# A change to a kernel

A Trainium2 kernel in Tile. Each change is traced through the code before it is run; then its result is given, and at the end why.

## The inputs

The reference program's inputs, by name, type and shape:

~~~text
x: float32 [16, 64, 256]
ctx_768: float32 [16, 1024, 192]
L0_xattn_Wq: float32 [256, 256]
L0_xattn_bq: float32 [256]
L0_xattn_Wk: float32 [256, 192]
L0_xattn_bk: float32 [256]
L0_xattn_Wv: float32 [256, 192]
L0_xattn_bv: float32 [256]
L0_attn_w_qkv: float32 [256, 768]
L0_attn_ln_w: float32 [256]
L0_attn_w_proj: float32 [256, 256]
L0_ffn_gate_w: float32 [8, 256]
L0_ffn_w1: float32 [8, 256, 704]
L0_ffn_w2: float32 [8, 704, 256]
L0_ffn_w3: float32 [8, 256, 704]
L0_ffn_sw1: float32 [256, 384]
L0_ffn_sw2: float32 [384, 256]
L0_ffn_sw3: float32 [256, 384]
L1_xattn_Wq: float32 [256, 256]
L1_xattn_bq: float32 [256]
L1_xattn_Wkv: float32 [512, 192]
L1_xattn_bkv: float32 [512]
L1_xattn_Wo: float32 [256, 256]
L1_xattn_bo: float32 [256]
L1_attn_attention_mask: int32 [4, 512]
L1_attn_ln_attn_g: float32 [256]
L1_attn_ln_attn_b: float32 [256]
L1_attn_Wq: float32 [256, 256]
L1_attn_bq: float32 [256]
L1_attn_Wk: float32 [256, 256]
L1_attn_bk: float32 [256]
L1_attn_Wv: float32 [256, 256]
L1_attn_bv: float32 [256]
L1_attn_ln_conv_g: float32 [256]
L1_attn_ln_conv_b: float32 [256]
L1_attn_conv_w: float32 [256, 64, 4]
L1_attn_conv_b: float32 [256]
L1_attn_ln_boom_g: float32 [256]
L1_attn_ln_boom_b: float32 [256]
L1_attn_Wb: float32 [1024, 256]
L1_attn_bb: float32 [1024]
L1_attn_Wu: float32 [256, 1024]
L1_attn_bu: float32 [256]
L1_ffn_router_W: float32 [256, 8]
L1_ffn_router_b: float32 [8]
L1_ffn_W1: float32 [8, 256, 1024]
L1_ffn_b1: float32 [8, 1024]
L1_ffn_W2: float32 [8, 1024, 256]
L1_ffn_b2: float32 [8, 256]
L2_xattn_Wq: float32 [256, 512]
L2_xattn_Wk: float32 [192, 512]
L2_xattn_Wv: float32 [192, 512]
L2_xattn_Wo: float32 [512, 256]
L2_xattn_bo: float32 [256]
L2_attn_theta_log: float32 [128]
L2_attn_nu_log: float32 [128]
L2_attn_gamma_log: float32 [128]
L2_attn_B_re: float32 [128, 256]
L2_attn_B_im: float32 [128, 256]
L2_attn_C_re: float32 [256, 128]
L2_attn_C_im: float32 [256, 128]
L2_attn_D: float32 [256]
L2_ffn_Wg: float32 [256, 8]
L2_ffn_bg: float32 [8]
L2_ffn_W1: float32 [8, 256, 1024]
L2_ffn_W2: float32 [8, 256, 1024]
L2_ffn_W3: float32 [8, 1024, 256]
L3_xattn_Wq: float32 [256, 512]
L3_xattn_Wk: float32 [192, 512]
L3_xattn_Wv: float32 [192, 512]
L3_xattn_Wo: float32 [512, 256]
L3_xattn_bo: float32 [256]
L3_attn_in_proj_w: float32 [256, 1024]
L3_attn_conv_w: float32 [512, 1, 3]
L3_attn_conv_b: float32 [512]
L3_attn_x_proj_w: float32 [512, 544]
L3_attn_dt_proj_w: float32 [512, 512]
L3_attn_dt_proj_b: float32 [512]
L3_attn_out_proj_w: float32 [512, 256]
L3_attn_A_log: float32 [512, 16]
L3_attn_D_param: float32 [512]
L3_ffn_k0: bool [512, 1024]
L3_ffn_k1: bool [1024, 1024]
L3_ffn_k2: bool [1024, 256]
L3_ffn_s0: float32 []
L3_ffn_s1: float32 []
L3_ffn_s2: float32 []
~~~

## The kernel

This version passes the check below. Parts that the changes do not touch are left out, as marked.

~~~python
from contextlib import ExitStack, nullcontext
from types import SimpleNamespace
import numpy as np
import concourse.bass as bass
import concourse.tile as tile
from concourse import mybir
from concourse.masks import make_causal_mask, make_identity, make_upper_triangular
F32 = mybir.dt.float32
I32 = mybir.dt.int32
U8 = mybir.dt.uint8
AF = mybir.ActivationFunctionType
ALU = mybir.AluOpType
AX = mybir.AxisListType
PSUM = bass.MemoryType.PSUM
B, S, D = 16, 64, 256
T = B * S
NT = T // 128
KEYS, CD = 1024, 192
HC = CD // 2
NK = KEYS // 128
E = 8
# ... lines 22 to 32 left out
CHUNK = 256
NC = T // CHUNK
class Net:
# ... lines 36 to 70 left out
        at = VEC_AT[name] + n
# ... lines 72 to 76 left out
    def pack(self, ahead=True):
        k = self.at
        self.at += 1
        self.start_pack(k)
        if ahead:
            self.start_pack(k + 1)
        return self.loaded.pop(k)
# ... lines 84 to 86 left out
    def carve(self, rows, *shape):
        n = int(np.prod(shape))
        v = self.ring_tile[:rows, self.ring_at : self.ring_at + n]
        self.ring_at += n
        assert self.ring_at <= RING
        if len(shape) == 2:
            v = v.rearrange("p (a b) -> p a b", b=shape[1])
        elif len(shape) == 3:
            v = v.rearrange("p (a b c) -> p a b c", b=shape[1], c=shape[2])
        return v
    def load(self, name, n=None):
        src = self.a[name] if n is None else self.a[name][n]
        w = self.carve(*src.shape)
        self.nc.sync.dma_start(w, src)
        return w
    def load_row(self, name):
        src = self.a[name]
        w = self.carve(1, src.shape[-1])
        self.nc.sync.dma_start(w, src)
        return w
    def load_ctx_weights(self, name, row):
        w = self.carve(HC + 1, 2, self.a[name].shape[-1])
# ... lines 109 to 147 left out
    def more_ctx(self, pool):
        for _ in range(2):
            n = len(self.ctx)
            cT = pool.tile([128, 2, KEYS], F32, name=f"ctxT{n}")
            self.nc.gpsimd.memset(cT[HC : HC + 1, 1, :], 1.0)
            ck = pool.tile([128, NK, CD], F32, name=f"ctx{n}")
            self.ctxT.append(cT)
            self.ctx.append(ck)
    def fetch_ctx(self, b, tokens=True):
        nc = self.nc
        n = self.ctx_n % len(self.ctx)
        self.ctx_n += 1
        cT, ck = self.ctxT[n], self.ctx[n]
        nc.sync.dma_start(
            cT[:HC], self.a["ctxT"][b].rearrange("(c p) k -> p c k", p=HC)
        )
        if tokens:
            nc.sync.dma_start(ck, self.a["ctx"][b])
        return cT, ck
# ... lines 167 to 170 left out
        self.nc.vector.tensor_reduce(nmx, sc, AX.X, ALU.max, negate=True)
        p = self.lp.tile([128, KEYS], F32, tag="p", bufs=2, name="p")
        self.nc.scalar.activation(p, sc, AF.Exp, bias=nmx, accum_out=sums)
        return p
    def keys_first(self, p, between=lambda: None):
        pT = self.lp.tile([128, NK, 128], F32, tag="pT", bufs=self.n_pT, name="pT")
        for g in range(2):
            ps = self.room_t([128, 4, 128])
            for u in range(4):
                at = (g * 4 + u) * 128
                self.nc.tensor.transpose(ps[:, u, :], p[:, at : at + 128], self.ident)
            if g or self.spare_dve:
                self.nc.scalar.copy(pT[:, 4 * g : 4 * g + 4, :], ps)
            else:
                self.nc.vector.tensor_copy(pT[:, 0:4, :], ps)
            if not g:
                between()
        return pT
    def averages(self, o, sums):
        r = self.small.tile([128, 1], F32, name="av_r")
        self.nc.vector.reciprocal(r, sums)
        on = self.lp.tile([128, CD + 1], F32, tag="on", bufs=2, name="on")
        self.nc.gpsimd.memset(on[:, CD:], 1.0)
        self.nc.vector.tensor_scalar(on[:, :CD], o, r, None, ALU.mult)
        return on
    def staggered(self, first, second, items):
        held = None
        for x in items:
            got = (x, first(x))
            if held is not None:
                second(*held)
            held = got
        second(*held)
    def pack_L0_first(self):
        self.slot()
# ... lines 206 to 221 stand in the diff
        self.spare_dve = True
        self.tag, self.tag_bufs = "t", 2
        self.hid_tag, self.hid_bufs = "pT", self.n_pT
        self.more_ctx(self.lp)
        self.norm_x()
        hT = self.hT
        def fetch(i):
            got = [self.fetch_ctx(2 * i + par, tokens=False) for par in range(2)]
            for par, (_, ck) in enumerate(got):
                nc.sync.dma_start(ck, self.a["ctx"][2 * i + par])
            return got
        with self.tc.manual_schedule(engines={mybir.EngineType.PE}):
            qT = self.act.tile([128, 2, T], F32, tag="htok", name="qT")
            for half in range(2):
                cols = bass.ts(half, 512)
                for o in range(2):
                    ps = self.misc([128, 512])
                    self.mm(ps, [(wq[:, c, o * 128 : (o + 1) * 128], hT[:, c, cols]) for c in range(2)])
                    nc.vector.tensor_scalar(
                        qT[:, o, cols], ps, self.col("L0x_bq", o), D**-0.5, ALU.add, ALU.mult
                    )
            qp = self.lp.tile([HC + 1, 2, T], F32, name="qp")
            for half in range(2):
                cols = bass.ts(half, 512)
                for ch in range(2):
                    rows = HC + ch
                    ps = self.misc([rows, 512])
                    self.mm(ps, [(wk[:, o, ch * HC : ch * HC + rows], qT[:, o, cols]) for o in range(2)])
                    self.evict(qp[:rows, ch, cols], ps)
            ctxs = {i: fetch(i) for i in range(2)}
            wqkv, wproj = self.load("L0a_wqkv"), self.load("L0a_wproj")
            attn = self.causal_attention(wqkv, wproj)
            def scores(i):
                ctx = ctxs.pop(i) if i in ctxs else fetch(i)
                if i == 2:
                    self.gate_w = self.load("L0f_gateT")
                    self.shared = tuple(self.load(f"L0f_{n}") for n in ("sw1", "sw3", "sw2"))
                sc = self.lps.tile([128, KEYS], F32, tag="sc", bufs=2, name="sc")
                for kh in range(2):
                    keys = bass.ts(kh, 512)
                    for ch in range(2):
                        for par in range(2):
                            b = 2 * i + par
                            nc.tensor.matmul(
                                sc[64 * par : 64 * par + 64, keys], qp[: HC + ch, ch, b * S : (b + 1) * S],
                                ctx[par][0][: HC + ch, ch, keys], start=ch == 0, stop=ch == 1,
                            )
                    if not kh:
                        attn.go()
                sums = self.one_sum()
                return ctx, sums, self.exp_rows(sc, sums)
            def averaged(i, ctx, sums, pT):
                o = self.misc([128, CD])
                for t in range(NK):
                    for par in range(2):
                        nc.tensor.matmul(
# ... lines 278 to 285 stand in the diff
                nc.tensor.transpose(ps[:HC, 0, :], on[:, :HC], self.ident)
                nc.tensor.transpose(ps[: HC + 1, 1, :], on[:, HC:], self.ident)
                onT = self.lp.tile([HC + 1, 2, 128], F32, tag="onT", bufs=2, name="onT")
                nc.vector.tensor_copy(onT[:HC, 0, :], ps[:HC, 0, :])
                nc.scalar.copy(onT[: HC + 1, 1, :], ps[: HC + 1, 1, :])
                return onT
            def output(i, onT):
                po = self.misc([128, D])
                self.mm(po, [(onT[: HC + ch, ch, :], wv[: HC + ch, ch, :]) for ch in range(2)])
                self.add_to_x(i, po)
# ... lines 296 to 309 stand in the diff
                attn.go()
# ... lines 311 to 319 stand in the diff
                    while k == 2 and attn.turned < NC:
                        yield
                    yield from self.shared_part(k)
            shared = parts()
            while attn.go():
                next(shared, None)
            for _ in shared:
                pass
        self.spare_dve, self.sb = False, None
    def pack_heads64(self, l):
        self.slot()
        wq, wkT, wv, wo = (self.load(f"{l}x_{n}") for n in ("Wq", "WkT", "Wv", "Wo"))
        bo = self.carve(128, D)
        self.nc.sync.dma_start(bo, self.a[f"{l}x_bo"][0].partition_broadcast(128))
        wv0, wv1 = (v.rearrange("p (n d) -> p n d", d=64) for v in (wv[:, :512], wv[:, 512:]))
        rooms = self.carve(40, 4, 128), self.carve(128, 4, 128), self.carve(128, 4, 128)
        return wq, wkT, wv0, wv1, wo, bo, rooms, (self.carve(128, 4, D), self.carve(128, 8, 64))
    def fetch_cut_ctx(self, b, tokens=True):
        nc = self.nc
        n = self.ctx_n % len(self.ctx)
        self.ctx_n += 1
        cT = self.ctxT[n].rearrange("p c k -> p (c k)")
        ck = self.ctx[n]
        src = self.a["ctxT"][b]
        nc.sync.dma_start(cT[:, :KEYS], src[:128])
        for kh in range(2):
            nc.sync.dma_start(cT[64 * kh : 64 * kh + 64, KEYS : KEYS + 512], src[128:, bass.ts(kh, 512)])
        if tokens:
            nc.sync.dma_start(ck, self.a["ctx"][b])
        return cT, ck
    def heads64(
        self, large=None, breathe=lambda place: None, finished=lambda i: None, first=lambda: None
    ):
        nc = self.nc
        wq, wkT, wv0, wv1, wo, bo, (sels, rb, vT), self.spent = self.pack()
        large = large or self.misc
        qpT, hT = {}, {}
        nc.gpsimd.iota(
            sels.rearrange("p h (r d) -> p h r d", r=2), pattern=[[1, 4], [32, 2], [0, 64]], base=0,
# ... lines 359 to 374 left out
        def queries(i):
# ... lines 376 to 382 left out
            qpT[i] = qT, [
                [self.lp.tile([128, 8, S], F32, tag=f"qp{n}", bufs=3, name=f"qp{n}") for _ in range(2)]
                for n in range(2)
            ]
        def with_keys(i, n):
            qT, qp = qpT[i]
            ps = [large([128, 4, 2, S]) for _ in range(2)]
# ... lines 390 to 401 left out
        def scores(i, par, g, sums, ctx, between):
            qp = qpT[i][1]
            sc = [self.lps.tile([128, KEYS], F32, tag="sc", bufs=2, name="sc") for _ in range(2)]
            for n in range(2):
                if n and between is not None:
                    with_keys(*between)
                for u in range(2):
                    h = 4 * g + 2 * u
                    for kh in range(2):
                        rows = slice(64 * kh, 64 * kh + 64) if n else slice(0, 128)
                        at = slice(KEYS, KEYS + 512) if n else bass.ts(kh, 512)
                        nc.tensor.matmul(
                            sc[u][:, bass.ts(kh, 512)],
                            qp[n][par][rows, h : h + 2, :].rearrange("p h q -> p (h q)"), ctx[0][rows, at],
# ... lines 416 to 431 left out
        def averages(x, pT, ck, onT):
# ... lines 433 to 438 left out
            for t in range(NK):
                for r in range(2):
                    cols = slice(64 * r, 64 * r + 64)
                    nc.tensor.matmul(
                        o2[cols, :].rearrange("p (u q) -> p u q", u=2), ck[:, t, 128:], pT[:, t, :, cols],
                        start=t == 0, stop=t == NK - 1,
                    )
            for t in range(NK):
                nc.tensor.matmul(
                    o, ck[:, t, :128], pT[:, t].rearrange("p u q -> p (u q)"), start=t == 0, stop=t == NK - 1
# ... lines 449 to 469 left out
        def values(onT):
            ps = [self.misc([128, 2, 128]) for _ in range(2)]
# ... lines 472 to 490 left out
        with self.tc.manual_schedule(engines={mybir.EngineType.PE}):
# ... lines 492 to 499 left out
            for k in range(len(steps) + 2):
                now = due = None
                if k < len(steps):
# ... lines 503 to 509 left out
                    if not g:
                        ctx = self.fetch_cut_ctx(2 * i + par)
                    now = {"x": x, "ctx": ctx, "onT": onT, "sums": sums}
                due, tile = tile, None
                breathe(0)
                if one is not None:
                    pT = self.lp.tile([128, NK, 2, 128], F32, tag="pT", bufs=1, name="pT")
# ... lines 517 to 525 left out
                if now is not None:
                    between = (i + 1, g) if par and i + 1 < NT else None
                    now["p"] = scores(*x, sums, ctx, between)
                breathe(3)
                if due is not None:
                    values(due["onT"])
                if one is not None:
                    averages(one["x"], pT, one["ctx"][1], one["onT"])
                if due is not None:
                    output(due["x"][0])
                    finished(due["x"][0])
                if one is not None and one["x"][1:] == (1, 1):
                    tile = one
                if now is not None and (par, g) == (0, 1):
                    if i + 2 < NT:
                        normalized(i + 2)
                    if i + 1 < NT:
                        queries(i + 1)
                one = now
    def pair_masks(self, pool=None):
        nc = self.nc
        pool = pool or self.lp
        of = pool.tile([8, 2, 128], I32, name="of")
        nc.gpsimd.iota(of, pattern=[[128, 2], [1, 128]], base=0, channel_multiplier=0)
        nc.vector.tensor_scalar(of, of, 4, None, ALU.logical_shift_right)
        mine = pool.tile([8, 2], F32, name="mine")
        sel = pool.tile([8, 2, 2, 128], F32, name="sel")
        head = sel[:, 1]
        nc.vector.tensor_copy(head, of)
        for h in range(2):
            nc.vector.tensor_scalar(mine[:, h : h + 1], self.lane[:8], 2.0, float(h), ALU.mult, ALU.add)
            nc.vector.tensor_scalar(sel[:, h], head, mine[:, h : h + 1], None, ALU.is_equal)
        own = pool.tile([128, 2], F32, name="own")
        nc.vector.tensor_scalar(own, self.pair4, 4.0, None, ALU.mult)
# ... lines 560 to 568 stand in the diff
                lw[:, c, :], self.pair4, self.col("L0a_lnw", c), self.col("L0a_lnw", c), ALU.mult, ALU.mult
            )
        sel, own = self.pair_masks(sb)
        self.routed = self.route_setup(2)
        def normalized(i, o):
            x = self.xs[:, i, :]
            mv, rs = self.norm_tile(x, 1e-5)
# ... lines 576 to 584 stand in the diff
            yield
            hT = sb.tile([128, 2, 128], F32, tag="hTs", bufs=3, name="hTs")
            self.evict(hT, self.transposed(o))
            yield
            yield
            ps = self.misc([128, 2, D])
            self.mm(ps.rearrange("p a b -> p (a b)"), [(hT[:, c, :], wqkv[:, c, :512]) for c in range(2)])
            sq = sb.tile([128, D], F32, tag="sq", bufs=3, name="sq")
            ss = self.small.tile([128, 2], F32, name="ss")
            for j in range(2):
                nc.scalar.activation(sq, ps[:, j, :], AF.Square, accum_out=ss[:, j : j + 1])
            nc.vector.tensor_scalar(ss, ss, 1.0 / D, 1e-6, ALU.mult, ALU.add)
            rr = self.small.tile([128, 2], F32, name="rr")
            nc.gpsimd.tensor_tensor(rr, ss, self.nhalf.to_broadcast([128, 2]), ALU.pow)
            nc.vector.tensor_tensor(qk, ps, rr.unsqueeze(2).to_broadcast([128, 2, D]), ALU.mult)
            pv = self.misc([128, D])
            self.mm(pv, [(hT[:, c, :], wqkv[:, c, 512:]) for c in range(2)])
            nc.scalar.copy(v, pv)
            for _ in range(3):
                yield
            pt = self.lps.tile([128, 2, 2, 128], F32, tag="t", bufs=2, name="pt")
            for j in range(2):
                for c in range(2):
                    nc.tensor.transpose(pt[:, j, c, :], qk[:, j, c * 128 : (c + 1) * 128], self.ident)
            for c in range(2):
                nc.vector.tensor_tensor(
                    qs[:, c], pt[:, 0, c, :].rearrange("p (b s) -> p b s", s=S).unsqueeze(2).to_broadcast([128, 2, 2, S]),
                    lw[:, c, :].unsqueeze(1).unsqueeze(3).to_broadcast([128, 2, 2, S]), ALU.mult,
                )
            nc.scalar.copy(kT, pt[:, 1])
            yield
            yield
            sc = [self.lps.tile([128, 2, 512], F32, tag="sc", bufs=2, name="sc") for _ in range(2)]
            for c in range(2):
                for b in range(2):
                    for j in range(4):
                        rows = slice(32 * j, 32 * j + 32)
                        at = (2 * c + b) * S
                        self.mm(
                            sc[j // 2][:, j % 2, at : at + S],
                            [(qs[rows, c, b].rearrange("p h q -> p (h q)"), kT[rows, c, b * S : (b + 1) * S])],
                        )
            sums = sb.tile([128, 2, 8], F32, tag="sums", bufs=3, name="sums")
            for jp in range(2):
# ... lines 629 to 637 left out
                nc.scalar.activation(p16[:, jp], sm, AF.Exp)
                nc.vector.tensor_reduce(sums[:, jp], p16[:, jp], AX.X, ALU.add)
            for _ in range(3):
                yield
            for jp in range(2):
                ps = self.lps.tile([128, 4, 128], F32, tag="t", bufs=2, name="pt")
                for n in range(4):
                    nc.tensor.transpose(
                        ps[:, n, :], p16[:, jp, 2 * n : 2 * n + 2].rearrange("p b k -> p (b k)"), self.ident
                    )
                self.evict(p16T[jp], ps)
# ... lines 649 to 651 left out
                r.rearrange("p b (c j) -> p j c b", j=4), sums.rearrange("p jp (u c b) -> p (jp u) c b", c=2, b=2)
            )
            yield
            pr = self.misc([8, 2, 128])
            for b in range(2):
                nc.tensor.transpose(pr[:, b, :], r[:, b, :], self.ident)
            rT = sb.tile([8, 2, 128], F32, tag="rT", bufs=3, name="rT")
            nc.scalar.copy(rT, pr)
            o = self.lps.tile([128, 2, 512], F32, tag="sc", bufs=2, name="o")
            for c in range(2):
                for par in range(2):
                    rows = slice(64 * par, 64 * par + 64)
                    for j in range(4):
                        n = 4 * c + j
                        nc.tensor.matmul(
                            o[32 * j : 32 * j + 32, par, c * 128 : c * 128 + 128],
                            v[rows, 32 * n : 32 * n + 32], p16T[j // 2][rows, 2 * (j % 2) + c, :], start=True, stop=True,
                        )
            o = o[:, :, : 4 * S].rearrange("p r (c n) -> p r c n", c=2)
            ym = sb.tile([128, 2, 2, S], F32, tag="ym", bufs=3, name="ym")
            nc.vector.tensor_scalar(ym, o[:, :, :, :S], own[:, 0:1], None, ALU.mult)
            for par in range(2):
                nc.vector.scalar_tensor_tensor(
                    ym[:, par], o[:, par, :, S:], own[:, 1:2], ym[:, par], ALU.mult, ALU.add
                )
            yield
            ps = self.misc([128, 2, 2, S])
            for c in range(2):
                self.mm(ps[:, c], [(sel[:, h, c, :], rT[:, :, 64 * h : 64 * h + 64]) for h in range(2)])
            yT = sb.tile([128, 2, 2, S], F32, tag="yT", bufs=3, name="yT")
            nc.vector.tensor_tensor(
                yT.rearrange("p c r q -> p r c q"), ym, ps.rearrange("p c r q -> p r c q"), ALU.mult
            )
            yield
            yield
# ... lines 687 to 692 stand in the diff
        def routing(g):
            if not g:
                self.htok = self.act.tile([128, NT, D], F32, tag="htok", name="htok")
                self.hT = self.act.tile([128, 2, T], F32, tag="hT", name="hT")
            for t in range(2):
                i = 2 * g + t
                normalized(i, self.htok[:, i, :])
                self.keep_row(i)
            for _ in range(2):
                yield
            for t in range(2):
                i = 2 * g + t
                cols = slice(i * 128, (i + 1) * 128)
                self.evict(self.hT[:, :, cols], self.transposed(self.htok[:, i, :]))
                yield
            ps = self.misc([128, 2, E])
            for t in range(2):
                cols = slice((2 * g + t) * 128, (2 * g + t + 1) * 128)
                self.mm(ps[:, t, :], [(self.hT[:, c, cols], self.gate_w[:, c, :]) for c in range(2)])
            s.turned = g + 1
            for _ in self.route(self.routed, ps, 2 * g):
# ... lines 714 to 722 stand in the diff
            if s.behind and next(s.behind[0], s) is s:
                s.behind.pop(0)
            return s.work or s.next < NT or s.behind
        s.go = go
        return s
    def pack_L1_xattn(self):
        self.slot()
        return tuple(self.load(f"L1x_{n}") for n in ("WqT", "K", "V", "Wo")) + (self.load_row("L1x_bo"),)
    def L1_xattn(self):
        nc = self.nc
        wq, wk, wv, wo, bo = self.pack()
        sel, own = self.pair_masks()
        sels = [self.lp.tile([40, 2, 128], F32, name=f"sels{n}") for n in range(2)]
        rTs = [self.lp.tile([40, 2, S], F32, name=f"rT{n}") for n in range(2)]
        for t in sels + rTs:
            nc.gpsimd.memset(t, 0.0)
        for h in range(2):
            nc.sync.dma_start(sels[0][32 * h : 32 * h + 8], sel[:, h])
            for half in range(2):
                at = 64 * half
                nc.sync.dma_start(sels[1][32 * h : 32 * h + 8, :, at : at + 64], sel[:, h, :, 64 - at : 128 - at])
        bias = self.lp.tile([128, D], F32, name="bias")
        def biases():
            bv = self.lp.tile([128, 2, 128], F32, name="bv")
            for c in range(2):
                nc.vector.tensor_scalar(bv[:, c, :], self.ones, self.col("L1x_bv", c), None, ALU.mult)
            ps = self.misc([128, D])
            self.mm(ps, [(bv[:, c, :], wo[:, c, :]) for c in range(2)] + [(self.ones[:1, :], bo)])
            nc.scalar.copy(bias, ps)
        qs = {}
        def queries(i):
            self.carry(i)
            mv, rs = self.norm_tile(self.xs[:, i, :], 1e-5)
            o = self.lp.tile([128, D], F32, tag="o", bufs=2, name="o")
            nc.vector.tensor_scalar(o, self.xs[:, i, :], mv[:, 0:1], rs, ALU.subtract, ALU.mult)
# ... lines 758 to 765 left out
            qs[i] = [self.lp.tile([128, 2, 2, 2, S], F32, tag=f"qs{n}", bufs=3, name=f"qs{n}") for n in range(2)]
            for m in range(2):
                for h in range(2):
                    nc.vector.tensor_scalar(
                        qs[i][0][:, m, :, h, :], ps[:, m, :].rearrange("p (b s) -> p b s", s=S),
                        self.col("L1x_bq", m), self.pair4[:, h : h + 1], ALU.add, ALU.mult,
                    )
            for r in range(2):
                nc.sync.dma_start(qs[i][1][64 * r : 64 * r + 64], qs[i][0][64 - 64 * r : 128 - 64 * r])
            yield
        kv = {}
        def keys_values(b):
            cT, _ = self.fetch_cut_ctx(b, tokens=False)
            kT = self.lp.tile([128, 2, KEYS], F32, tag="kT", bufs=2, name="kT")
            v = self.lp.tile([128, NK, D], F32, tag="v", bufs=2, name="v")
            kv[b] = kT, v
            def half(kh):
                return slice(64 * kh, 64 * kh + 64)
            def keys(o):
                cols = slice(o * 128, (o + 1) * 128)
                ps = [self.misc([128, 512]) for _ in range(2)]
                for kh in range(2):
                    nc.tensor.matmul(ps[kh], wk[:, kh, cols], cT[:, bass.ts(kh, 512)], start=True, stop=False)
                for kh in range(2):
                    nc.tensor.matmul(
                        ps[kh], wk[half(kh), 2, cols], cT[half(kh), KEYS : KEYS + 512], start=False, stop=True
                    )
                nc.vector.tensor_scalar(kT[:, o, :512], ps[0], self.col("L1x_bk", o), None, ALU.add)
                nc.scalar.activation(kT[:, o, 512:], ps[1], AF.Identity, bias=self.col("L1x_bk2", o))
            def values(s):
                ps = [self.misc([128, 2, D]) for _ in range(2)]
                for u in range(2):
                    at = (2 * s + u) * 128
                    for kh in range(2):
                        nc.tensor.matmul(
                            ps[kh][:, u, :], cT[:, 512 * kh + at : 512 * kh + at + 128], wv[:, 0, :],
                            start=u == 0, stop=False,
                        )
                for u in range(2):
                    at = (2 * s + u) * 128
                    for kh in range(2):
                        nc.tensor.matmul(
                            ps[kh][:, u, :], cT[half(kh), KEYS + at : KEYS + at + 128], wv[half(kh), 1, :],
                            start=False, stop=u == 1,
                        )
                for kh in range(2):
                    self.evict(v[:, 4 * kh + 2 * s : 4 * kh + 2 * s + 2, :], ps[kh])
            return [lambda: keys(0), lambda: values(0), lambda: keys(1), lambda: values(1)]
        def scores(b, g, sums):
            kT = kv[b][0]
            sc = [self.lps.tile([128, KEYS], F32, tag="sc", bufs=2, name="sc") for _ in range(2)]
            c = g // 2
            for kh in range(2):
                at = bass.ts(kh, 512)
                for u in range(2):
                    j = (2 * g + u + 2 * kh) % 4
                    rows = slice(32 * j, 32 * j + 32)
                    self.mm(
                        sc[u][:, at],
                        [(qs[b // 2][kh][rows, c, b % 2].rearrange("p h q -> p (h q)"), kT[rows, c, at])],
                    )
            return [self.exp_rows(sc[u], sums[:, 2 * g + u : 2 * g + u + 1]) for u in range(2)]
        def averages(b, g, pT, o):
            v = kv[b][1]
            for t in range(NK):
                for u in range(2):
                    n = 2 * g + u
                    j = (n + 2 * t) % 4
                    nc.tensor.matmul(
                        o[32 * j : 32 * j + 32, t % 2, n // 4, :], v[:, t, 32 * n : 32 * n + 32], pT[u][:, t, :],
                        start=t < 2, stop=t >= NK - 2,
# ... lines 837 to 861 left out
        with self.tc.manual_schedule(engines={mybir.EngineType.PE, mybir.EngineType.DVE}):
            biases()
            for piece, turn in zip(keys_values(0), (None, *[queries(0)] * 3)):
                piece()
                if turn is not None:
                    next(turn)
        with self.tc.manual_schedule(engines={mybir.EngineType.PE}):
            held, work = None, {}
            one, two = queries(1), queries(2)
            ahead = (one,), (one, two), (one, two), (two,)
            steps = [(b, g) for b in range(B) for g in range(4)]
            for k in range(len(steps) + 4):
                now, pT = None, []
                if held is not None:
                    hb, hg, p, hs = held
                    for u in range(2):
                        pT.append(self.keys_first(p[u]))
                if k < len(steps):
# ... lines 880 to 883 left out
                    if not k:
                        more.pop(0)()
                    now = (b, g, scores(b, g, sums), sums)
                for piece in work.pop((k, "early"), ()):
                    piece()
                if k < len(steps):
                    if more:
                        more.pop(0)()
                    if not b:
                        for turn in ahead[g]:
                            next(turn)
                    elif b % 2 == 0 and g < 3 and b // 2 + 2 < NT:
                        if not g:
                            ahead = queries(b // 2 + 2)
                        next(ahead)
# ... lines 899 to 902 left out
                for piece in work.pop((k, "late"), ()):
                    piece()
                if held is not None and hg == 3:
# ... lines 906 to 909 left out
                    work[k + 1, "early"] = [lambda hs=hs, par=par, rT=rTs[i % 2]: shares(hs, par, rT)]
                    if par:
                        work[k + 2, "early"] = [lambda ym=ym, rT=rTs[i % 2]: weigh(ym, rT)]
                        work[k + 3, "late"] = [lambda i=i, ym=ym: project(i, ym)]
# ... lines 914 to 931 left out
    def gate_softmax(self, ps):
        nc = self.nc
        n = ps.shape[1]
        _, mx = self.over_experts(ps, ALU.max, "g_mx")
# ... lines 936 to 938 left out
        r, _ = self.over_experts(p, ALU.add, "g_sum")
# ... lines 940 to 942 left out
    def first_largest(self, x, name, m=None):
        nc = self.nc
        n = x.shape[1]
        _, mx = self.over_experts(x, ALU.max, f"{name}_mx")
# ... lines 947 to 949 left out
        _, at = self.over_experts(m, ALU.max, f"{name}_at")
        nc.vector.tensor_tensor(m, m, at, ALU.is_equal)
        return m
    def two_largest(self, x, m1=None, m2=None):
# ... lines 954 to 956 left out
        rest = self.gate("t_rest", n)
        nc.vector.scalar_tensor_tensor(rest, m1, -3e38, x, ALU.mult, ALU.add)
        m2 = self.first_largest(rest, "t2", m2)
# ... lines 960 to 962 left out
    def route_setup(self, k):
        r = SimpleNamespace()
# ... lines 965 to 968 left out
        at = self.act.tile([128, 2, NT], I32, tag="route_at", name="route_at")
        r.at = [at[:, n] for n in range(k)]
        r.seen = self.routes.tile([128, E], F32, tag="route_seen", name="route_seen")
# ... lines 972 to 982 left out
    def route(self, r, logits, first, weighed=None, among_chosen=False):
# ... lines 984 to 986 left out
        tiles = slice(first, first + n)
        p = logits if among_chosen else self.gate_softmax(logits)
        masks = [m[:, tiles, :] for m in r.masks]
        if len(masks) == 2:
            _, both = self.two_largest(p, *masks)
# ... lines 992 to 998 left out
        at = pool.tile([128, k, n], F32, bufs=self.gate_bufs, name="s_at")
        for m, to in zip(masks, (at[:, x] for x in range(k))):
# ... lines 1001 to 1010 left out
        for x in range(k):
            for i in range(n):
# ... lines 1013 to 1018 left out
                which.append((w, c))
# ... lines 1020 to 1026 left out
        if among_chosen:
            _, mx = self.over_experts(p, ALU.max, "g_mx")
# ... lines 1029 to 1032 left out
            g, _ = self.over_experts(w, ALU.add, "g_sum")
# ... lines 1034 to 1061 left out
    def L0_ffn(self):
# ... lines 1063 to 1065 left out
        with self.tc.manual_schedule(engines={mybir.EngineType.PE}):
            experts, part = self.block_experts(self.routed, L0_BLOCKS), self.shared_part(NC - 1)
            next(experts)
            for _ in range(2):
                next(part)
            next(experts, None)
            for _ in part:
# ... lines 1073 to 1098 left out
    def ranks(self, mask, seen, place):
        nc = self.nc
        n = mask.shape[1]
        ahead = self.gate("ahead", n)
        for i in range(n):
            nc.vector.tensor_copy(ahead[:, i, :], seen) if not i else nc.vector.tensor_tensor(
                ahead[:, i, :], ahead[:, i - 1, :], mask[:, i - 1, :], ALU.add
            )
        nc.vector.tensor_tensor(seen, ahead[:, n - 1, :], mask[:, n - 1, :], ALU.add)
        def flat(x):
            return x.rearrange("p i e -> p (i e)")
        def rank():
            ps = self.misc([128, n, E])
            self.mm(flat(ps), [(self.upto, flat(mask)), (self.ones, flat(ahead))])
            nc.vector.tensor_tensor(place, ps, mask, ALU.mult)
        return rank
    def block_experts(self, r, n_blocks, later=False):
# ... lines 1116 to 1133 left out
        of = self.lp.tile([128, n_blocks], F32, name="of")
# ... lines 1135 to 1141 left out
        at = self.lp.tile([128, n_blocks], F32, name="at_block")
# ... lines 1143 to 1155 left out
        if later:
            rows = self.routes.tile([128, n_blocks], I32, name="rows_later")
            behind = self.lp.tile([128, n_blocks], F32, name="behind")
            nc.vector.scalar_tensor_tensor(behind, at, 0.0, of, ALU.mult, ALU.add)
            nc.vector.tensor_scalar(rows, behind, self.lane, None, ALU.add)
            self.rows[1:] = [rows] * (n_blocks - 1)
        for m, to in zip(r.masks, r.at):
# ... lines 1163 to 1165 left out
            slot, _ = self.over_experts(t, ALU.add, "back_r")
# ... lines 1167 to 1193 left out
    def carry(self, i, room=None, tag="back", bufs=4):
        if self.routed is None:
            return
        for n, (at, g) in enumerate(zip(self.routed.at, self.routed.gates)):
            y = self.lp.tile([128, D], F32, tag=tag, bufs=bufs, name="back") if room is None else room[:, n, :]
# ... lines 1199 to 1239 left out
    def L2_ffn(self):
        nc = self.nc
        self.routed = r = self.route_setup(2)
        for _ in self.route(r, self.logits, 0, among_chosen=True):
# ... lines 1244 to 1253 left out
        for k, m in enumerate(r.masks):
            t = self.gate("l2_t")
            nc.vector.tensor_tensor(t, late, m, ALU.mult)
            out, _ = self.over_experts(t, ALU.add, f"l2_late{k}")
            nc.vector.tensor_tensor(t, r.place, first.unsqueeze(1).to_broadcast([128, NT, E]), ALU.add)
            nc.vector.tensor_tensor(t, t, m, ALU.mult)
            slot, _ = self.over_experts(t, ALU.add, f"l2_slot{k}")
# ... lines 1261 to 1265 left out
        for e in range(E):
            w1, w2, w3 = self.pack()
            if e == 3:
                self.early = [
# ... lines 1270 to 1272 left out
                for w, n in zip(self.early, ("xT", "dt")):
# ... lines 1274 to 1302 left out
    def pack_L1_attn(self):
        self.slot()
        cv = self.carve(128, 2, 4, 128)
        self.nc.sync.dma_start(cv, self.a["L1a_conv"])
        return cv, self.load("L1a_WqT"), self.load("L1a_WkT"), self.load("L1a_WvT")
    def pack_L1_boom(self):
# ... lines 1309 to 1311 left out
        b2 = self.carve(E, D)
        self.nc.sync.dma_start(b2, self.a["L1f_b2"])
        return boom, gate, b2
    def L1_attn(self):
        nc = self.nc
        (cv, *qkv), ((wb, wu, bu), (rw, rb), b2) = self.pack(), self.pack(ahead=False)
# ... lines 1318 to 1358 left out
        by_features = [None] * NC
        def part(p):
# ... lines 1361 to 1387 left out
            for m, name in zip(qkv, "qkv"):
                ps = self.misc([128, 2, CHUNK])
                got.append(features(p, name))
# ... lines 1391 to 1400 left out
            for y in (k, v):
                flat = q.rearrange("p c t -> p (c t)")
                nc.vector.tensor_tensor_scan(flat, later, flat, 0.0, ALU.mult, ALU.add)
# ... lines 1404 to 1445 left out
        def routing(first):
# ... lines 1447 to 1454 left out
            for piece, _ in enumerate(self.route(routed, ps, first, gates)):
                if first and not piece:
                    experts = self.block_experts(routed, L1_BLOCKS, True)
                    next(experts)
                yield
            if first:
                next(experts, None)
            yield
            gTs = []
            for t in range(4):
                pg = self.misc([E, 128])
                nc.tensor.transpose(pg, gates[:, t, :], self.ident)
                gTs.append(self.lp.tile([E, 128], F32, tag="gT", bufs=4, name="gT"))
# ... lines 1468 to 1475 left out
        with self.tc.manual_schedule(engines={mybir.EngineType.PE}):
            parts = [part(0), part(1), routing(0), part(2), part(3), routing(4)]
            for p in turns:
                next(parts[int(p)])
        self.start_pack(self.at)
        self.routed, self.gate_bufs = routed, 1
    def pack_L2_attn(self):
# ... lines 1483 to 1485 left out
        d = self.carve(128, D)
        self.nc.sync.dma_start(d, self.a["L2a_D"].partition_broadcast(128))
        return br, bi, cr[:, 0, :], ci[:, 0, :], d
    def L2_xattn_attn(self):
        with self.tc.manual_schedule(engines={mybir.EngineType.PE}):
            lru = self.recurrence()
            self.heads64(breathe=lru.go, finished=lru.more)
            self.start_pack(self.at)
            while lru.go():
                pass
    def recurrence(self):
        nc = self.nc
        s = SimpleNamespace(ready=0, next=0, work=None)
        w = []
        ex = self.lp.tile([128, 4], F32, name="ex")
        at = VEC_AT["L2a_logs"]
# ... lines 1502 to 1546 left out
        def flat(x):
            return x.rearrange("p b s -> p (b s)")
        def chunk(k):
            if not w:
                w.extend(self.pack(ahead=False))
            br, bi, cr, ci, dd = w
            os = []
            for t in range(2):
                x = self.xs[:, 2 * k + t, :]
                mv, rs = self.norm_tile(x, 1e-5)
                os.append(self.lp.tile([128, D], F32, tag="os", bufs=2, name="os"))
# ... lines 1558 to 1568 left out
            for n, m in enumerate((br, bi)):
# ... lines 1570 to 1572 left out
                nc.scalar.activation(flat(u), ps, AF.Copy, scale=gamma)
                bu.append(u)
# ... lines 1575 to 1584 left out
            nc.vector.tensor_tensor_scan(flat(gr), decay, flat(ur), 0.0, ALU.mult, ALU.add)
            nc.vector.tensor_tensor_scan(flat(gi), decay, flat(ui), 0.0, ALU.mult, ALU.add)
# ... lines 1587 to 1593 left out
            nc.vector.scalar_tensor_tensor(flat(hn), flat(hn), -1.0, flat(t2), ALU.mult, ALU.subtract)
            for _ in range(2):
                yield
            for t in range(2):
                po = self.misc([128, D])
                at = slice(t * 128, (t + 1) * 128)
                self.mm(po, [(flat(hr)[:, at], cr), (flat(hn)[:, at], ci)])
# ... lines 1601 to 1620 left out
        def go(place=0):
            if place == 3:
                return
            if s.work is None and s.next < NC and s.ready >= 2 * s.next + 2:
                s.work = chunk(s.next)
                s.next += 1
            if s.work is not None and next(s.work, s) is s:
                s.work = None
            return s.work is not None or s.next < NC
        def more(i):
            s.ready = i + 1
        s.go, s.more = go, more
        return s
    def pack_L3_attn(self):
        self.slot()
        shape = {n: self.a[f"L3a_{n}"].shape for n in ("in", "bc", "out")}
        got = self.carve(*shape["in"]), self.carve(128, 4, 512), self.carve(*shape["bc"]), self.carve(*shape["out"])
        return *got, self.carve(128, 8, 256)
    def fetch_L3_ffn(self, room):
        got = []
        for (name, f), to in zip((("L3f_k0", 1024), ("L3f_k1", 1024), ("L3f_k2", D)), room):
# ... lines 1642 to 1644 left out
            got.append(v)
        return got
    def L3(self, ctx_pool):
        tc, nc = self.tc, self.nc
        with ExitStack() as stack:
# ... lines 1650 to 1657 left out
            with (
                tc.tile_pool(name="sb_L3x", bufs=1, side="left", reuse_waits="tile") as self.lp,
                tc.tile_pool(name="ps_L3x", bufs=1, space=PSUM, reuse_waits="tile") as self.lps,
            ):
                self.heads64(
                    lambda shape: self.lps.tile(shape, F32, tag="t", bufs=2, name="large"),
                    lambda place: ssm.go(), ssm.more, ssm.first,
# ... lines 1665 to 1670 left out
            for i in range(0, NT, 2):
                while ssm.done < i + 2:
                    ssm.go(hurry=2)
                for n, share in enumerate(dense(i, 2)):
                    if i or n > 1:
                        ssm.go(share, hurry=2)
    def state_space(self):
# ... lines 1678 to 1681 left out
        s = SimpleNamespace(ready=0, done=0, rate=1.1, credit=0.0, prepared=0, started=0)
        al = self.sb.tile([128, 4 * N], F32, name="al")
        at = VEC_AT["L3a_A"]
# ... lines 1685 to 1694 left out
        def rooms(pool, name, n):
# ... lines 1696 to 1699 left out
        def first():
            w.extend(self.pack(ahead=False))
            x, dt = self.early
# ... lines 1703 to 1707 left out
        def weights():
            for n, to in zip(("in", "bc", "out"), (w[0], w[2], w[3])):
# ... lines 1710 to 1713 left out
        def prepare(k):
            win, wdt, wbc, *_ = w
            ug = ugs[k % 2]
            os = []
            for t in range(2):
                x = self.xs[:, 2 * k + t, :]
                mv, rs = self.norm_tile(x, 1e-5)
                os.append(self.sb.tile([128, D], F32, tag="os", bufs=2, name="os"))
# ... lines 1722 to 1773 left out
        def fetch(k, c, jp):
            got = []
            for j in range(2):
# ... lines 1777 to 1781 left out
                got.append(rep)
            return got
        def items(k):
# ... lines 1785 to 1797 left out
            for at, (c, jp) in enumerate(slots):
# ... lines 1799 to 1802 left out
                for half in range(2):
                    for j in range(2):
                        das.append(das.pop(0))
# ... lines 1806 to 1817 left out
                        flat = h.rearrange("p g t -> p (g t)")
                        nc.vector.tensor_tensor_scan(
                            flat, da.rearrange("p g b s -> p (g b s)"), flat, 0.0, ALU.mult, ALU.add
# ... lines 1821 to 1849 left out
        s.prep, s.work = weights(), None
        def go(share=1.0, hurry=1):
            for _ in range(hurry):
                if s.prep is None and s.prepared < NC and s.ready >= 2 * s.prepared + 2 and s.prepared <= s.done // 2 + 1:
                    s.prep = prepare(s.prepared)
                got = None if s.prep is None else next(s.prep, s)
                if got is s:
                    s.prepared += s.prep.gi_code is prepare.__code__
                    s.prep = None
                if got is WAIT:
                    break
            if s.work is None and s.started < s.prepared:
                s.work = items(s.started)
                s.started += 1
            self.spare_dve = s.work is not None
            s.credit = min(s.credit + share * s.rate, 2 * s.rate)
            while s.work is not None and s.credit >= 1:
                s.credit -= 1
                if next(s.work, s) is s:
                    s.work = None
        def more(i):
            s.ready = i + 1
        s.go, s.more, s.first = go, more, first
        s.x = rooms(self.sb, "x", 6)
        s.rep = rooms(self.sb, "rep", 4)
        s.xn = s.repn = 0
        return s
    def dense_setup(self):
# ... lines 1878 to 1896 left out
        sc = self.lp.tile([128, 3], F32, name="sc")
# ... lines 1898 to 1905 left out
        def dense(first, tiles):
# ... lines 1907 to 1914 left out
            def layer(name, w, x, chunks, k):
                r = self.lp.tile([128, 8, CHUNK], F32, tag=name, bufs=1, name=name)
                for m in range(8):
# ... lines 1918 to 1920 left out
                    if m % 2 or chunks > 2:
                        next(others, None)
# ... lines 1923 to 1987 left out
    def run(self, layers):
# ... lines 1989 to 2000 left out
        self.loaded, self.at, self.ctx_n = {}, 0, 0
        def layer(name):
            side = "left" if "xattn" in name or name == "L0_first" else "right"
            with (
                tc.tile_pool(name=f"sb2_{name}", bufs=1, side="right", reuse_waits="tile")
                if name == "L0_first" else nullcontext() as sb,
                tc.tile_pool(name=f"sb_{name}", bufs=1, side=side, reuse_waits="tile") as self.lp,
                tc.tile_pool(
# ... lines 2009 to 2017 left out
        with (
            tc.tile_pool(name="const", bufs=1) as const,
            tc.tile_pool(name="ring", bufs=2) as self.ring,
            tc.tile_pool(name="act", bufs=1) as self.act,
            tc.tile_pool(name="small", bufs=4) as self.small,
            tc.tile_pool(name="hbm", bufs=1, space=bass.MemoryType.DRAM) as hbm,
        ):
            self.hs = hbm.tile([T + 1, D], F32, name="hs")
            self.ys = hbm.tile([L0_BLOCKS * 128, D], F32, name="ys")
            self.dus = [hbm.tile([512, 2, CHUNK], F32, name=f"dus{k}") for k in range(NC)]
            self.bcs = [hbm.tile([32, CHUNK], F32, name=f"bcs{k}") for k in range(NC)]
# ... lines 2029 to 2032 left out
            ctx = tc.tile_pool(name="ctx", bufs=1)
            self.ctxT, self.ctx = [], []
            self.more_ctx(ctx.__enter__())
            with tc.tile_pool(name="routes", bufs=1) as self.routes:
                for name in layers[:-1]:
                    layer(name)
            self.L3(ctx)
# ... lines 2040 to 2058 left out
def arrange(i):
# ... lines 2060 to 2073 left out
    turned = np.arange(D).reshape(2, 2, 64)[:, ::-1].reshape(D)
# ... lines 2075 to 2077 left out
        at = slice(64 * (g % 2), 64 * (g % 2) + 64)
        blocks[at, g // 2, :, at] = conv[g].transpose(1, 2, 0)
    vec = {
        "L0x_bq": cols(i["L0_xattn_bq"]), "L0a_lnw": cols(i["L0_attn_ln_w"]), "L1x_bq": cols(i["L1_xattn_bq"]),
        "L1x_bk": cols(k_b), "L1x_bk2": cols(k_b[turned]), "L1x_bv": cols(v_b),
# ... lines 2083 to 2093 left out
    out = {
        "x": by_partition(i["x"].reshape(T, D)),
        "ctx": i["ctx_768"].reshape(B, NK, 128, CD).transpose(0, 2, 1, 3),
        "ctxT": i["ctx_768"].transpose(0, 2, 1),
        "vecs": np.concatenate([vec[n] for n, _ in VECS], 1),
# ... lines 2099 to 2104 left out
        "L1x_K": np.concatenate([k_w[:128], k_w[:128, turned], k_w[128:], k_w[128:, turned]]),
        "L1x_V": np.concatenate([v_w, v_w[128:]]),
        "L1x_Wo": np.concatenate([i["L1_xattn_Wo"].T, i["L1_xattn_Wo"].T[turned]]), "L1x_bo": row(i["L1_xattn_bo"]),
# ... lines 2108 to 2160 left out
~~~

## The check

Each version is built for the chip and then run in the instruction-level simulator with its race detector on. The run must end, and the outputs must be finite and agree with the reference within bounds. A version can fail by a data race, a semaphore race, a deadlock, NaN or inf, wrong values, a read of memory that it has not written, or a refusal by the build. The simulator fills memory that was never written with NaN and refuses most reads of bytes that still belong to an earlier tile. Tile gives a tile its slot at its first write; tiles of one tag take their slots in the order in which the code first writes them, while other ready work may be reordered; a deadlock over slots is found when the kernel is built.

## Change 1, to the kernel above

~~~diff
--- before.py
+++ after.py
@@ -206,16 +206,13 @@
         return self.load("L0x_WqT"), self.load("L0x_Wk"), self.load_ctx_weights("L0x_WvT", "L0x_bv")
     def pack_L0_room(self):
         self.slot()
-        rooms = []
-        for _ in range(3):
-            p16 = self.carve(128, 2, 8, S)
-            qk = p16[:, 0].rearrange("p n k -> p (n k)").rearrange("p (a d) -> p a d", d=D)
-            p16T = self.carve(128, 2, 4, 128)
-            early = p16T.rearrange("p j n q -> p (j n q)")
-            qs = early[:, :512].rearrange("p (c b q) -> p c b q", c=2, b=2)
-            kT = early[:, 512:768].rearrange("p (c q) -> p c q", c=2)
-            rooms.append((qs, kT, self.carve(128, D), qk, p16, [p16T[:, j] for j in range(2)]))
-        return rooms
+        return [self.L0_room(self.carve(128, 1024), self.carve(128, 1024), self.carve(128, D)) for _ in range(3)]
+    def L0_room(self, p16, early, v):
+        qk = p16[:, :512].rearrange("p (a d) -> p a d", d=D)
+        qs = early[:, :512].rearrange("p (c b q) -> p c b q", c=2, b=2)
+        kT = early[:, 512:768].rearrange("p (c q) -> p c q", c=2)
+        p16T = early.rearrange("p (j n q) -> p j n q", j=2, n=4)
+        return qs, kT, v, qk, p16.rearrange("p (j n k) -> p j n k", j=2, n=8), [p16T[:, j] for j in range(2)]
     def L0_first(self):
         nc = self.nc
         wq, wk, wv = self.pack(ahead=False)
@@ -278,8 +275,6 @@
                             o[64 * par : 64 * par + 64, :], pT[:, t, 64 * par : 64 * par + 64], ctx[par][1][:, t, :],
                             start=t == 0, stop=t == NK - 1,
                         )
-                    if t == NK // 2 - 1:
-                        attn.go()
                 return self.averages(o, sums)
             def by_features(on):
                 ps = self.misc([128, 2, 128])
@@ -296,14 +291,12 @@
             held = tail = None
             for n in range(NT + 2):
                 got = (n, *scores(n)) if n < NT else None
-                attn.go()
                 if tail is not None:
                     onT = by_features(tail[1])
                 attn.go()
                 if held is not None:
                     i, ctx, sums, p = held
                     pT = self.keys_first(p, attn.go)
-                attn.go()
                 if tail is not None:
                     output(tail[0], onT)
                     attn.ready = tail[0] + 1
@@ -311,9 +304,10 @@
                 tail = None
                 if held is not None:
                     tail = i, averaged(i, ctx, sums, pT)
-                attn.go()
-                attn.go()
                 held = got
+            for cT, ck in zip(self.ctxT[2:2], self.ctx[2:2]):
+                flat = cT.rearrange("p c k -> p (c k)")
+                attn.rooms.append(self.L0_room(flat[:, :1024], flat[:, 1024:], ck.rearrange("p n d -> p (n d)")[:, :D]))
             del self.ctxT[2:], self.ctx[2:]
             def parts():
                 for k in range(3):
@@ -560,9 +554,8 @@
         return sel, own
     def causal_attention(self, wqkv, wproj):
         nc = self.nc
-        s = SimpleNamespace(ready=0, next=0, turned=0, work=[], behind=[])
+        s = SimpleNamespace(ready=0, next=0, turned=0, rest=0, work=[], behind=[], rooms=[])
         sb = self.sb
-        rooms = []
         lw = sb.tile([128, 2, 2], F32, name="lw")
         for c in range(2):
             nc.vector.tensor_scalar(
@@ -576,9 +569,10 @@
             nc.vector.tensor_scalar(o, x, mv[:, 0:1], rs, ALU.subtract, ALU.mult)
             return o
         def tile(i):
-            if not rooms:
-                rooms.extend(self.pack(ahead=False))
-            qs, kT, v, qk, p16, p16T = rooms[i % 3]
+            if not i:
+                s.rooms.extend(self.pack(ahead=False))
+            room = s.rooms.pop(0)
+            qs, kT, v, qk, p16, p16T = room
             qs = qs.rearrange("p c b (h q) -> p c b h q", h=2)
             o = normalized(i, sb.tile([128, D], F32, tag="os", bufs=3, name="os"))
             yield
@@ -687,6 +681,7 @@
             po = self.misc([128, D])
             self.mm(po, [(yT[:, c].rearrange("p r q -> p (r q)"), wproj[:, c, :]) for c in range(2)])
             self.add_to_x(i, po)
+            s.rooms.append(room)
             if i % 2:
                 s.behind.append(routing(i // 2))
             yield
@@ -714,9 +709,11 @@
                 yield
                 yield
         def go():
-            if len(s.work) < 3 and s.next < s.ready:
+            s.rest -= 1
+            if (s.rooms or not s.next) and s.next < s.ready and s.rest <= 0:
                 s.work.append(tile(s.next))
                 s.next += 1
+                s.rest = 3
             for w in list(s.work):
                 if next(w, s) is s:
                     s.work.remove(w)
~~~

### Trace

1. Hunks in order.
   - Hunk 1: `pack_L0_room` carves 1024, 1024 and D floats three times, and `L0_room` makes the views qs, kT, v, qk, p16, p16T.
   - Hunk 2: the `attn.go()` in the middle of `averaged` goes.
   - Hunks 3 and 4: four more `attn.go()` calls leave the loop. A `zip` over `ctxT[2:2]` is added.
   - Hunk 5: `s` gains `rest` and `rooms`.
   - Hunks 6 and 7: `tile` pops a room and appends it back after `add_to_x`.
   - Hunk 8: `go` starts a tile only with a free room, a ready x and `s.rest <= 0`.

2. Views. The old carves were (2,8,64) = 1024, (2,4,128) = 1024 and 256 floats, in that order. The new arguments are evaluated in the same order with the same sizes. qk is `p16[:, :512]`, the bytes of old `p16[:, 0]`. j=2, n=8 gives k=64; j=2, n=4 gives q=128. Bytes and shapes are unchanged.

3. The slice `[2:2]` is empty, so `attn.rooms` gains nothing and no context buffer is reused after `del`.

4. Can `pop(0)` meet an empty list? The first start has `not s.next` true, and the same `go` runs the new generator, whose `if not i` extends the list to three rooms before popping. Later starts require `s.rooms`, and the pop again follows in the same call. One start per call closes this.

5. Calls per iteration n are now: A inside `scores`, B after `by_features`, C inside `keys_first`, D after `attn.ready = tail[0] + 1`. At n=8 A is absent; at n=9 A and C are absent. A tile's resumes are: #1 norm, #2 hT, #4 qkv, #7 pt, #9 two `sc`, #12 p16T, #13 `o` in tag sc, #14 weigh, #16 project and room return, #17 end.

6. Suspicion: at A the `sc` of `scores` is half written, and PE order is manual. With two slots, a tile at #9 there would need both slots and would wait for PE work queued behind it. Number the calls: n=2 D is 1, n=3 is 2-5, n=4 is 6-9, n=5 is 10-13, n=6 is 14-17, n=7 is 18-21, n=8 is 22-24, n=9 is 25-26.
   - Tile 0 becomes ready at n=2 D and starts at call 1.
   - Tile 1 waits for `ready` 2: call 5. Tile 2: call 9.
   - Tile 3 is ready at n=5, but the rooms are out. Tile 0's #16 is call 16, so tile 3 starts at 17, again a D.
   - Tile 1's #16 is call 20, so tile 4 starts at 21.
   
   At every A (2, 6, 10, 14, 18) live tiles are at #2, #6, #10 or #14. None takes tag sc. #9 always falls on D while scores run, so this deadlock is absent.

7. Calls at C: `keys_first` evicts its first `ps` before `between()`, and #12, which takes tag t, also transposes and evicts within its resume. The first pT half is SBUF. No open PSUM tile of the printed loop spans B or D either: `averaged` finishes before the next call, and its middle call is gone.

8. Room reuse. Tile 3 writes qs and v of tile 0's room after call 17; tile 0's last read of v and p16T is at #13, call 13. Those accesses lie in one ring tile, traced in that order, so the dependency is recorded. Tags with bufs=3 (`os`, `hTs`, `sq`, `sums`, `sm`, `r`, `rT`, `ym`, `yT`) serve at most three tiles holding rooms; a tile between #16 and #17 touches none of them.

9. Removed calls carry no explicit waits, but they carried progress. What consumes that progress after the loop? `parts()` holds back only `k == 2 and attn.turned < NC`; parts 0 and 1 start unconditionally. `shared_part(k)` is left out; its use as the FFN over chunk k points to reading `self.hT` for tiles 2k and 2k+1, which `routing(k)` writes by `self.evict(self.hT[:, :, cols], ...)`.

10. Before the change an iteration has 9 calls. Tile 3 is ready at n=5 D with 4 calls left in n=5, then 9 in n=6, so its #16 falls in n=7, well inside the loop. `routing(1)` then has the rest of n=7, n=8 and n=9 to fill chunk 1. Parts 0 and 1 therefore needed no guard.

11. After the change, `routing(0)` is appended at call 20 (tile 1's #16) and resumed there once. Its evictions are at resumes #3 and #4, calls 22 and 23. The first `next(shared, None)` follows call 27, so part 0 finds its columns written.

12. Tile 3 starts at 17, so its #16 is call 32, after the loop. `routing(1)` is resumed from call 32 at the earliest; its resume #3 is call 34 and #4 is call 35. Part 0 is first resumed after call 27. If it has Y yields, part 1 starts in resume Y+1, after call 27+Y. Safe order needs Y >= 8; nothing in `parts` enforces it.

13. How large is Y? The body is left out. `self.hid_tag = "pT"` gives hidden tiles slots of 1024 floats, which is four 128-row chunks of CHUNK=256 columns. That suggests about four hidden steps and two output tiles, near six yields, but this is an estimate. With six, part 1 starts after call 33, before either eviction of chunk 1.

14. What would the read find? `self.hT = self.act.tile(..., tag="hT")` was newly taken in `routing(0)`, and only columns 0-255 were written. Columns 256-511 would have no writer traced before the read, so no dependency could order it behind `routing(1)`. The bytes belong to the earlier tile of that tag or were never written by this one. The simulator refuses that.

15. Part 2: `attn.turned < NC` still holds it. Tile 5 starts at 25, tile 6 at 33, tile 7 at 37 with #16 at 52, so `go` ends and `turned` reaches 4. No hang over rooms is seen. `gate_w` is loaded in `scores(2)`, before call 1.

16. Weighing. Views, rooms, the pop and the phase of tag sc all close on printed lines. The remaining danger is part 1 of the shared expert outrunning `routing(1)`, since chunk 1 now arrives at calls 34-35 and the guard covers only k == 2. It depends on an unseen yield count, so it is likely rather than certain. The forecast is a refused read of `self.hT` columns not yet written; should Y be eight or more, the version would be expected to pass.

Verdict before the run: it reads memory that it has not written, or goes out of bounds (chance of passing: 46 in 100).

### Result

The version deadlocked.

~~~text
DeadlockException: Deadlock detected!
Tile route_seen_8947 (needed by I-8948, InstMemset from kernel.py::969) is waiting for a slot of tag 'route_seen' (without tag= or offset=, a tile's tag is its name) of pool 'routes' (bufs=1); all of that tag's slots are held by route_seen_332.
Tile on_949 (needed by I-950, InstMemset from kernel.py::193) is waiting for a slot of tag 'on' (without tag= or offset=, a tile's tag is its name) of pool 'sb_L0_first' (bufs=2); all of that tag's slots are held by on_668, on_798.
Tile sc_681 (needed by I-684, InstMatmult from kernel.py::52) is waiting for a slot of tag 'sc' (without tag= or offset=, a tile's tag is its name) of pool 'ps_L0_first' (bufs=2); all of that tag's slots are held by sc_675, sc_680.
Tile w_2462 (needed by I-2463, InstDMACopy from kernel.py::100) is waiting for a slot of tag 'w' (without tag= or offset=, a tile's tag is its name) of pool 'ring' (bufs=2); all of that tag's slots are held by w_151, w_444.
If the tiles on a line above must be live at the same time, raise bufs= for their tag or give some of them another tag.
  line 2155, in kernel: nc = program(arrays)
  line 2149, in program: with tile.TileContext(nc) as tc:
~~~

## Trying a fix

The message shows `sc_681`, first written by I-684, waiting while `sc_675` and `sc_680` hold both slots of tag `sc`. `sc_675` is the scores tile: the numbers leave room for its four `kh == 0` matmuls. `sc_680` and `sc_681` are a causal tile's pair, and I-684 is its third matmul (`j == 2`). Step 6 placed that pair on D, but `tile` has two yields after `normalized`, so the pair comes at resume 10. Tile 0 starts at call 1 and reaches it at call 10, an A call; with nine calls an iteration it fell on D, and change 1 left four. PE order then puts the second `kh` half of `sc_675` behind I-684. The pair must wait for a call outside the open scores, whatever the phase. The hazard of step 12 needs its own guard per chunk.

~~~diff
--- before.py
+++ after.py
@@ -265,5 +265,7 @@
                             )
                     if not kh:
+                        attn.half = True
                         attn.go()
+                        attn.half = False
                 sums = self.one_sum()
                 return ctx, sums, self.exp_rows(sc, sums)
@@ -312,5 +314,5 @@
             def parts():
                 for k in range(3):
-                    while k == 2 and attn.turned < NC:
+                    while attn.turned < (NC if k == 2 else k + 1):
                         yield
                     yield from self.shared_part(k)
@@ -555,5 +557,5 @@
     def causal_attention(self, wqkv, wproj):
         nc = self.nc
-        s = SimpleNamespace(ready=0, next=0, turned=0, rest=0, work=[], behind=[], rooms=[])
+        s = SimpleNamespace(ready=0, next=0, turned=0, rest=0, work=[], behind=[], rooms=[], half=False)
         sb = self.sb
         lw = sb.tile([128, 2, 2], F32, name="lw")
@@ -609,4 +611,6 @@
             yield
             yield
+            while s.half:
+                yield
             sc = [self.lps.tile([128, 2, 512], F32, tag="sc", bufs=2, name="sc") for _ in range(2)]
             for c in range(2):
~~~

Tile 0's pair moves from call 10 to call 11, after the whole scores tile and its exp are traced, so both slots can come free; tiles 1 and 2 move from 14 and 18 to 15 and 19. The later resumes shift by one call, and the three rooms still bound the three-buffer tags. The chunk guard ends because `go` finishes every routing. The remaining risk is a PSUM tile that the left-out `shared_part` may keep open across yields, beside attention tiles that now run later. Chance of passing: 77 in 100.

The patched version passed the check.

The run confirms that the patched version builds and passes; it was not run on a chip. The wait on `s.half` cures the deadlock and gives up only the tile's progress at that call. Dropping the `attn.go()` in `scores` would also keep the pair out of the open tile. The guard per chunk rests on step 9's reading of the left-out `shared_part`; no run tested it alone, so neither its need nor its effect is proven.

## Why change 1 failed

A generator resumed between the two halves of `scores` must not take a pair of tag `sc`: with `bufs=2` one slot is already taken, and under `manual_schedule` the matmuls that finish the open tile stand behind the pair's on PE. The rule follows from the message and the code.

The kernel before the change also called inside `scores`. Its nine calls in each iteration from n=1 to n=7 put every resume 10 that falls there (tiles 0 to 4) at the call after `attn.ready`; from n=8 on no `scores` runs. Its resume 14, which did fall inside `scores`, takes no tile of that tag: it transposes the second p16T half through a tile of tag `t`.

On a chip. The build stops while the instructions are being ordered, so no program exists and nothing reaches a chip.

The trace in hindsight. Step 6 asked the right question and closed it on a wrong count from step 5. The hunk ends with `yield` after `o = normalized(...)`, and the kernel, after "lines 576 to 584 stand in the diff", prints another `yield` before `hT`. Step 5 counted one.

From hT on, every resume moves up by one, and from `o` on by three, because a `yield` inside the `jp` loop runs twice: hT #3, qkv #5, pt #8, the two `sc` #10, p16T #13 and #14, `o` #16, weigh #17, project and room return #19. Step 6 itself listed #10 among the resumes at A.

The calls of steps 6, 8, 11, 12, 15 and 16 shift too: by the failing version's count, tile 3 starts at call 20, a C and not a D, and `routing(1)` begins at 38 at the earliest, with evictions at 40 and 41, so step 12's bound becomes Y >= 14. In step 7 the resume at C that takes tag t is #8 (`pt`), not #12; it also evicts within its resume, so that conclusion stands. Step 16 repeats the error of step 6 where it says that the phase of tag `sc` closes.

The second suspicion, `shared_part(1)` outrunning `routing(1)`, was not run in the failing version, since the build stopped first. In the patched version `while attn.turned < (NC if k == 2 else k + 1)` holds back each part.

To carry over. When a change alters how often an interleaved generator is resumed under a manual PE order, count every `yield`, including those where hunk and kernel join, and check which resume lands between the two halves of a tile whose tag the generator also takes.
